# A change to a kernel

A Trainium2 kernel in raw Bass. Each change is traced through the code before it is run; then its result is given, and at the end why.

## The inputs

From the reference program:

~~~python
kernel_name = 'mk_xattn_ffn_d1_seqx_r4_b57ee9'
~~~

The reference program's inputs, by name, type and shape:

~~~text
x: float32 [32, 256, 256]
ctx_1024: float32 [32, 256, 256]
fside_Bx1xSxS2_0: float32 [32, 1, 256, 256]
L0_xattn_Wq: float32 [1024, 256]
L0_xattn_Wk: float32 [1024, 256]
L0_xattn_Wv: float32 [1024, 256]
L0_xattn_Wo: float32 [256, 1024]
L0_ffn_input_ids: int32 [2, 128]
L0_ffn_gate_w: float32 [16, 256]
L0_ffn_gate_b: float32 [16]
L0_ffn_w13: float32 [16, 256, 256]
L0_ffn_w2: float32 [16, 256, 128]
L0_ffn_w13_s: float32 [256, 256]
L0_ffn_w2_s: float32 [256, 128]
~~~

## The kernel

This version passes the check below. Parts that the changes do not touch are left out, as marked.

~~~python
from contextlib import ExitStack
import concourse.bass as bass
from concourse import mybir
F32 = mybir.dt.float32
F32R = mybir.dt.float32r
U32 = mybir.dt.uint32
I32 = mybir.dt.int32
BF16 = mybir.dt.bfloat16
ALU = mybir.AluOpType
ACT = mybir.ActivationFunctionType
AXX = mybir.AxisListType.X
P = 128
EPS = 1e-5
TOPK = 4
ROUTE_SCALE = 2.5
BIG = 3.0e38
DMA = 16
# ... lines 18 to 20 left out
BATCH_TOKENS = 256
# ... lines 22 to 24 left out
GROUP_START = [sum(GROUP_BATCHES[:g]) for g in range(GROUPS + 1)]
EARLY = GROUP_START[-1] - 1
SET_BATCHES = 2
SET_TILES = SET_BATCHES * BATCH_TILES
SETS = GROUP_START[-1] // SET_BATCHES
GROUP_SETS = [n // SET_BATCHES for n in GROUP_BATCHES]
FIRST_SET = [start // SET_BATCHES for start in GROUP_START]
# ... lines 32 to 35 left out
def units_filled(s):
    rows = (s - FIRST_SET[group_of(s)] + 1) * SET_BATCHES * BATCH_TOKENS * TOPK
# ... lines 38 to 47 left out
        self.sem, self.count = sem, 0
# ... lines 49 to 59 left out
    def tile(self, n):
        return self.tiles[n % self.size]
    def sem(self, n):
        return self.sems[n % self.size]
    def wait(self, eng, n):
        eng.wait_ge(self.sem(n), DMA * (n // self.size + 1))
def f32(ap):
    return ap.bitcast(F32)
# ... lines 68 to 71 left out
class Shared:
    def __init__(self, ctx, nc, B, S, D, n_exp):
        def sb(name, shape, dt=F32):
            return ctx.enter_context(nc.sbuf_tensor(name, shape, dt))
        def sem(name):
            return ctx.enter_context(nc.semaphore(name))
        self.ident = sb("ident", [P, P])
# ... lines 79 to 81 left out
        self.rows = Ring(sb, sem, "rows", 5, [P, S // P, D], F32)
# ... lines 83 to 103 left out
        self.raw = [(w[:, 1, 512:512 + D // P * h1], w[:, 0, 512 + D:512 + 2 * D]) for w in spare]
        self.raw += [(block[:, 0:D // P * h1], block[:, D // P * h1:D // P * h1 + D]) for block in self.blocks]
        self.x_third = [nc.alloc_sbuf_tensor_at(f"x_third{n}", [P, D // P, S], F32R, offset=wv_at + 4 * ((2 * n + 1) * ATTENTION_WIDTH + 512))
                        for n in range(2)]
        self.gate_third = nc.alloc_sbuf_tensor_at("gate_third", [P, S // P, EXPERT_WIDTH], F32, offset=wv_at + 4 * (512 + D))
        self.sw13 = [w[:, :, 0:2 * EXPERT_WIDTH + n_exp] for w in self.wv]
        self.hidden_third = [w[:, :, 288:288 + P] for w in self.wv]
# ... lines 111 to 116 stand in the diff
                            for g in range(GROUPS)]
        self.xn_rows = nc.dram_tensor("xn_rows", [EARLY, S, D], F32, kind="Internal").ap()
        self.router = Router(ctx, nc, self)
# ... lines 120 to 139 left out
class Router:
    LEAD = N_EXPERTS // 2
    def __init__(self, ctx, nc, shared):
        def sb(what, shape, dt=F32):
            return ctx.enter_context(nc.sbuf_tensor("r_" + what, shape, dt))
        def sem(what):
            return ctx.enter_context(nc.semaphore("r_" + what))
        self.shared = shared
# ... lines 148 to 158 left out
        self.ends = sb("ends", [P, SETS, N_EXPERTS])
# ... lines 160 to 245 left out
    def place(self, eng, chain, s, k):
        opens = s in FIRST_SET
        rank, count = self.pos[s % 2][:, 0:SET_TILES, :], self.pos[s % 2][:, SET_TILES, :]
        ends, room, following = self.ends[:, s, :], self.room[:, :], self.following[:, :]
# ... lines 250 to 320 left out
    def tabulate(self, dve, g):
        ends = self.ends[:, FIRST_SET[g]:FIRST_SET[g + 1], :].rearrange("p s e -> p (s e)")
# ... lines 323 to 342 left out
    shared.attention_operands = operands
def emit_attention(nc, shared, block, ident_dram, gate_wT, gate_b, iota, x, ctxT, mask, wqT, wkT, wvT, woT, x2, w13_sT, w2_sT, w13T, w2T):
    B, S, D = x.shape
    INNER = wqT.shape[1]
    DH = 64
    H = INNER // DH
    NT = S // P
    NK = D // P
    NP = H // 2
    NE = INNER // P
    G = B * H
    EXP_LAG, T_LAG, PV_LAG, SUM_LAG = 1, 3, 4, 5
# ... lines 355 to 357 left out
    BN_STEPS, AG_STEP, XN_STEPS, XT_STEP = (0, 2), 4, (8, 9), 10
# ... lines 359 to 370 stand in the diff
    PLACED = max(PLACES) + 1
# ... lines 372 to 389 left out
    shared.scattered_before = scattered
# ... lines 391 to 396 left out
    with ExitStack() as ctx:
        def sb(name, shape, dt=F32):
            return ctx.enter_context(nc.sbuf_tensor(name, shape, dt))
        def sem(name):
            return ctx.enter_context(nc.semaphore(name))
        def pair_of(name, shape):
            return sb(name + "_hi", shape, F32R), sb(name + "_lo", shape, F32R)
# ... lines 404 to 406 left out
        wo = pair_of("wo", [P, NE, D])
# ... lines 408 to 423 left out
        ident = shared.ident
        def x_tile(name, shape, dt):
            return {"x_in0": shared.rows.tile(3), "x_in1": shared.rows.tile(4)}.get(name) or sb(name, shape, dt)
        x_in = Ring(x_tile, sem, "x_in", 4, [P, NT, D], F32)
        c_in = Ring(sb, sem, "c_in", 2, [P, NK, S], F32)
# ... lines 429 to 431 left out
        xn = shared.rows.tile(2)
# ... lines 433 to 435 left out
        att = pair_of("att", [P, NE, S])
        att_sum = [sb(f"att_sum{i}", [P, S]) for i in range(2)]
# ... lines 438 to 461 left out
        sv = Ring(sb, sem, "sv", 2, [P, NT, D], F32)
        COPIES = P // (2 * N_EXPERTS)
        gate = sb("gate_parts", [P, NK, COPIES, 2 * N_EXPERTS], F32R)
# ... lines 465 to 468 left out
        veps2, rstd2 = sb("veps2", [P, NT]), sb("rstd2", [P, NT])
        s_bn2, s_agg2, s_veps2, s_rstd2, s_xn2 = (sem(n) for n in ("s_bn2", "s_agg2", "s_veps2", "s_rstd2", "s_xn2"))
        s_gatehi, s_gatelo, s_iota, s_ones = (sem(n) for n in ("s_gatehi", "s_gatelo", "s_iota", "s_ones"))
        pj = [ctx.enter_context(nc.psum_tensor(f"pj{i}", [P, 512], F32)) for i in range(2)]
        pS = [ctx.enter_context(nc.psum_tensor(f"pS{i}", [P, NT, S], F32)) for i in range(2)]
        pT = [ctx.enter_context(nc.psum_tensor(f"pT{i}", [P, NT, S], F32)) for i in range(2)]
        pV = [ctx.enter_context(nc.psum_tensor(f"pV{i}", [P, 512], F32)) for i in range(2)]
        s_whi, s_wlo = sem("s_whi"), sem("s_wlo")
        s_olo, s_small, s_sum = sem("s_olo"), sem("s_small"), sem("s_sum")
# ... lines 478 to 480 left out
        s_pj, s_hi, s_pjfree = sem("s_pj"), sem("s_hi"), sem("s_pjfree")
        s_S, s_T, s_PV = sem("s_S"), sem("s_T"), sem("s_PV")
        s_max, s_exp, s_rinv, s_norm = sem("s_max"), sem("s_exp"), sem("s_rinv"), sem("s_norm")
        s_pthi, s_ptlo, s_atthi, s_attlo = sem("s_pthi"), sem("s_ptlo"), sem("s_atthi"), sem("s_attlo")
        s_bn, s_agg, s_veps, s_rstd, s_xn = sem("s_bn"), sem("s_agg"), sem("s_veps"), sem("s_rstd"), sem("s_xn")
        s_chi, s_clo = sem("s_chi"), sem("s_clo")
        uses, number = {}, {}
        def use(step, what):
            number[what] = len(number)
            uses.setdefault(step, []).append(what)
# ... lines 491 to 512 stand in the diff
            for part, at in enumerate(V_STEPS):
                n, late = divmod(g - at, H)
                if late == 0 and n < B and (n or at >= 0):
                    use(g, ("v", n, part))
                if g == part and at < 0:
                    use(g, ("v", 0, part))
        steps = range(max(uses) + 1)
        def start_up(weight, part):
# ... lines 521 to 523 left out
            part(first[0])
            for i in range(K_HERE[0], Q_HERE[0]):
                weight(i)
            for what in first[1:]:
                part(what)
            for i in range(Q_HERE[0], V_HERE[0]):
# ... lines 530 to 535 stand in the diff
            return slice(a * DH, (a + 1) * DH)
        def stacked_here(eng, pair, a):
            eng.wait_ge(s_qkst[pair % 2][a], 2 * DMA * (pair // 2 + 1))
        shared.banks_read = [(s_pjfree, max(n for n in number.values() if n % 2 == i) + 1) for i in range(2)]
        shared.finished = [(s_pj, len(number)), (shared.s_warm, 1), (router.s_weight, SETS - 1), (s_attlo, G // 2)]
        @block.sync
        def _(sp):
            def load_x(n):
                if n < B:
                    if n >= x_in.size:
                        sp.wait_ge(s_x2out[n % x_in.size], DMA * (n // x_in.size))
                        sp.wait_ge(s_xn2, NT * (min(n - x_in.size, EARLY - 1) + 1))
                    sp.dma_start(x_in.tile(n)[:, :, :], x[n].rearrange("(p t) d -> p t d", p=P)).then_inc(x_in.sem(n), DMA)
# ... lines 549 to 555 left out
            def load_mask(n):
                if n < B:
                    if n >= 2:
                        sp.wait_ge(s_max, H * (n - 1))
# ... lines 560 to 570 left out
            def stack(pair):
                src, to = qk_sp[qk_buf(pair)], qk_st[pair % 2]
                sp.wait_ge(s_pjfree, number[("q", pair)] + 1)
                if pair == 0:
                    sp.wait_ge(s_qkz, 4)
                for a in range(2):
                    if pair >= 2:
                        sp.wait_ge(s_S, 2 * (pair - 2) + a + 1)
                    sp.dma_start(f32(to[half(a), a, :, :]), f32(src[half(a), K_HI:Q_LO, :])).then_inc(s_qkst[pair % 2][a], DMA)
                    sp.dma_start(f32(to[half(1 - a), a, 0:2, :]), f32(src[half(a), K_HI:Q_LO + 1:Q_LO, :])).then_inc(
                        s_qkst[pair % 2][a], DMA)
            def store(b):
                sp.wait_ge(s_pjfree, number[("wo", b, WO_LAST)] + 1)
# ... lines 584 to 612 left out
            sp.wait_ge(s_wlo, ways.index(x_in.tile(1)) + 1)
# ... lines 614 to 619 left out
            for g in steps:
# ... lines 621 to 635 left out
                if g == SHARED_STEP - 6:
                    sp.wait_ge(s_clo, B)
# ... lines 638 to 640 left out
                    sp.wait_ge(s_pj, number[("xT", B - 1)] + 1)
                    sp.dma_start(xn[:, :, :], shared.xn_rows[0].rearrange("(p t) d -> p t d", p=P)).then_inc(shared.s_first_rows[0], DMA)
                    for n in range(2):
                        kept = B - x_in.size + n
                        sp.wait_ge(s_x2out[n], DMA * (kept // x_in.size + 1))
                        sp.wait_ge(s_xn2, NT * (kept + 1))
                        sp.dma_start(x_in.tile(n)[:, :, :], shared.xn_rows[n + 1].rearrange("(p t) d -> p t d", p=P)).then_inc(
                            shared.s_first_rows[n + 1], DMA)
                if g == WEIGHTS_STEP - 4:
                    sp.wait_ge(s_pj, number[("v", B - 1, 2 * NT - 1)] + 1)
                    for n in range(2):
                        shared.load_weights(sp, n, w13T, w2T)
                if 0 <= g - WEIGHTS_STEP < 4:
                    sp.wait_ge(s_pj, number[("q", B * NP - 1)] + 1)
                    for n in range(2 * (g - WEIGHTS_STEP) + 2, 2 * (g - WEIGHTS_STEP) + 4):
                        shared.load_weights(sp, n, w13T, w2T)
# ... lines 657 to 663 stand in the diff
        def _(pool):
            pool.memset(mhalf[:, :], -0.5).then_inc(s_const, 1)
# ... lines 666 to 678 left out
            def split_context(b):
                if b >= 2:
                    pool.wait_ge(s_pj, max(number[("k", b * NP - NP - 1)], number[("v", b - 2, 2 * NT - 1)]) + 1)
                c_in.wait(pool, b)
                pool.tensor_copy(cT[b % 2][0][:, :, :], c_in.tile(b)[:, :, :]).then_inc(s_chi, 1)
            def split_context_low(b):
                hi, lo = cT[b % 2]
                pool.wait_ge(s_chi, b + 1)
                pool.tensor_tensor(lo[:, :, :], c_in.tile(b)[:, :, :], f32(hi[:, :, :]), ALU.subtract).then_inc(s_clo, 1)
            def att_lo(pair):
                pool.wait_ge(s_atthi, pair + 1)
                j = pair % NP
                pool.tensor_tensor(att[1][:, j, :], att_sum[pair % 2][:, :], f32(att[0][:, j, :]), ALU.subtract).then_inc(s_attlo, 1)
# ... lines 692 to 701 left out
            def apply_norm2(b, t):
                if t == 0:
                    pool.wait_ge(s_rstd2, b + 1)
                    if b >= 2:
                        pool.wait_ge(shared.s_xnout[b % 2], DMA * (b // 2))
                        pool.wait_ge(s_pj, number[("rT", b - 2)] + 1)
                pool.tensor_scalar(xn2[b % 2][:, t, :], x_in.tile(b)[:, t, :], mv2[:, t, 0:1], rstd2[:, t:t + 1],
                                   ALU.subtract, ALU.mult).then_inc(s_xn2, 1)
            def scatter(b, t, j):
                g = sum(b >= start for start in GROUP_START[1:GROUPS])
                if t + j == 0:
                    if b % SET_BATCHES == 0:
                        pool.wait_ge(router.s_slot, b // SET_BATCHES + 1)
# ... lines 715 to 722 left out
            for g in range(G):
                b, h = divmod(g, H)
                if wo_weight(g) is not None:
# ... lines 726 to 728 left out
                    pool.tensor_tensor(lo, staged(i), f32(hi), ALU.subtract).then_inc(s_olo, 1)
# ... lines 730 to 738 left out
                if h == CS_STEPS[0] and b + 1 < B:
                    split_context(b + 1)
                if h == CS_STEPS[1] and b + 1 < B:
# ... lines 742 to 750 stand in the diff
                        pool.wait_ge(s_pjfree, number[("rk", s)] + 1)
# ... lines 752 to 758 stand in the diff
            def bank(what):
                n = number[what]
# ... lines 761 to 763 left out
            def fill(what):
# ... lines 765 to 778 left out
                elif kind == "lg":
                    if n == 0:
                        pe.wait_ge(s_gatelo, 1)
                    pe.wait_ge(s_pjfree, number[("rT", n)] + 1)
# ... lines 783 to 786 left out
                elif kind == "lt":
                    pe.wait_ge(s_pjfree, number[("lg", min((n + 1) * SET_BATCHES, EARLY) - 1)] + 1)
# ... lines 789 to 800 left out
                elif kind == "q":
                    b, j = divmod(n, NP)
                    if b == 0 and j % (NP // 2) == 0:
                        pe.wait_ge(s_wlo, Q_HERE[2 * j // NP])
                    pe.wait_ge(s_pjfree, number[("xT", b)] + 1)
# ... lines 806 to 809 left out
                elif kind == "k":
                    b, j = divmod(n, NP)
                    if b == 0 and j % (NP // 2) == 0:
                        pe.wait_ge(s_wlo, K_HERE[2 * j // NP])
# ... lines 814 to 818 left out
                else:
# ... lines 820 to 823 left out
                    for k in range(first, end):
                        pe.wait_ge(s_attlo, n * NP + k + 1)
                        last = split_products(pe, ps[:, 0:D], [a[:, k, t * P:(t + 1) * P] for a in att],
                                              [w[:, k, :] for w in wo], k == first, k == end - 1)
                last.then_inc(s_pj, 1)
            def scores(g):
                pair, a = divmod(g, 2)
                plain, stacked = qk_sp[qk_buf(pair)], qk_st[pair % 2]
                stacked_here(pe, pair, a)
                if g >= 2:
                    pe.wait_ge(s_max, g - 1)
# ... lines 835 to 839 left out
            def transpose_probs(g):
# ... lines 841 to 844 left out
                for t in range(NT):
# ... lines 846 to 851 stand in the diff
                pe.wait_ge(s_ptlo, g + 1)
                if a == 0 and j % (NP // 2) == 0:
                    pe.wait_ge(s_pjfree, number[("v", b, NT - 1 if j == 0 else 2 * NT - 1)] + 1)
                if g >= 2:
                    pe.wait_ge(s_sum, g - 1)
                for k in range(NT):
                    for part in range(2):
                        last = pe.matmul(pV[g % 2][:, 0:S], V[:, k, j, 2 * a:2 * a + 2, :],
                                         PT[g % PT_RING][part][:, k, :], start=k + part == 0, stop=k == NT - 1 and part == 1)
# ... lines 861 to 864 left out
            for g in steps:
# ... lines 866 to 876 stand in the diff
                for what in todo[2:]:
                    fill(what)
        @block.scalar
        def _(act):
            def weight_hi(i):
                act.wait_ge(s_stage[i], DMA)
                act.activation(chunks[i][1][0], staged(i), ACT.Copy).then_inc(s_whi, 1)
            def hi_part(what):
# ... lines 885 to 887 left out
                act.wait_ge(s_pj, number[what] + 1)
                ps = pj[number[what] % 2]
                if kind == "xT":
                    if n >= 2:
                        act.wait_ge(s_pj, number[("q", (n - 1) * NP - 1)] + 1)
                    last = act.activation(xnT[n % 2][0][:, :, :], ps[:, :].rearrange("p (k s) -> p k s", k=NK), ACT.Copy)
                elif kind == "rT":
                    if n:
                        act.wait_ge(s_pj, number[("lg", n - 1)] + 1)
                    last = act.activation(xrT[0][:, :, :], ps[:, :].rearrange("p (k s) -> p k s", k=NK), ACT.Copy)
                elif kind == "v":
                    half_at, t = divmod(what[2], NT)
                    if n and t == 0:
                        act.wait_ge(s_PV, (n - 1) * H + (half_at + 1) * H // 2)
                    j = half_at * NP // 2
                    last = act.activation(V[:, t, j:j + NP // 2, 0:4:3, :],
                                          ps[:, :].rearrange("p (j a d) -> p j a d", a=2, d=DH), ACT.Copy)
                else:
                    if n >= QK_RING:
# ... lines 907 to 912 stand in the diff
                    weight_hi(i)
# ... lines 914 to 916 left out
                if 0 <= n < G:
                    act.wait_ge(s_max, n + 1)
# ... lines 919 to 925 left out
                n = g - SUM_LAG
                if 0 <= n < G:
                    pair, a = divmod(n, 2)
                    act.wait_ge(s_PV, n + 1)
# ... lines 930 to 937 stand in the diff
                    act.wait_ge(s_T, m + 1)
# ... lines 939 to 953 stand in the diff
                                   ACT.Copy).then_inc(s_gatehi, 1)
                if g == SHARED_STEP:
                    act.wait_ge(s_pj, number[("v", B - 1, 2 * NT - 1)] + 1)
                    act.wait_ge(shared.s_sw, 2 * DMA)
                    act.activation(shared.sw13[0][:, :, 0:2 * EXPERT_WIDTH], c_in.tiles[0][:, :, :], ACT.Copy)
                    act.activation(shared.sw13[0][:, :, 2 * EXPERT_WIDTH:], shared.gate[:, :, :], ACT.Copy)
                    act.activation(shared.sw2[0], c_in.tiles[1][:, 0, :], ACT.Copy).then_inc(shared.s_swhi, 1)
                if g in SET_FROM:
                    t = SET_FROM.index(g)
                    act.wait_ge(s_pjfree, number[("lt", t)] + 1)
# ... lines 964 to 966 left out
        def _(dve):
            his = [0]
            def statistics(b, t):
                if t == 0:
                    x_in.wait(dve, b)
                dve.bn_stats(st6[:, t, :], x_in.tile(b)[:, t, :]).then_inc(s_bn, 1)
# ... lines 973 to 977 left out
            def apply_norm(b, t):
                if t == 0:
                    dve.wait_ge(s_rstd, b + 1)
                    if b:
                        dve.wait_ge(s_pj, number[("xT", b - 1)] + 1)
                dve.tensor_scalar(xn[:, t, :], x_in.tile(b)[:, t, :], mv[:, t, 0:1], rstd[:, t:t + 1],
                                  ALU.subtract, ALU.mult).then_inc(s_xn, 1)
            def statistics2(b, t):
                dve.wait_ge(s_pjfree, number[("wo", b, NT + t)] + 1)
                if b and t == 0:
                    dve.wait_ge(s_xn2, NT * b)
                dve.bn_stats(st62[:, t, :], x_in.tile(b)[:, t, :]).then_inc(s_bn2, 1)
# ... lines 990 to 994 left out
            def lo_part(what):
                kind, n = what[0], what[1]
                ps = pj[number[what] % 2]
                if kind == "lg":
                    dve.wait_ge(s_pj, number[what] + 1)
# ... lines 1000 to 1050 left out
            def weight_lo(i):
                hi, lo = chunks[i][1]
                dve.wait_ge(s_whi, i + 1)
                dve.tensor_tensor(lo, staged(i), f32(hi), ALU.subtract).then_inc(s_wlo, 1)
# ... lines 1055 to 1060 left out
            for g in steps:
                b, h = divmod(g, H)
                if 0 <= g < G:
# ... lines 1064 to 1069 left out
                    if g >= E_RING:
                        dve.wait_ge(s_T, g - E_RING + 1)
# ... lines 1072 to 1075 left out
                    last.then_inc(s_max, 1)
                if 0 <= g - EXP_LAG < G:
                    inverse_sums(g - EXP_LAG)
                n = g - SUM_LAG
                if 0 <= n < G:
                    pair, a = divmod(n, 2)
                    dve.wait_ge(s_small, n + 1)
# ... lines 1083 to 1097 stand in the diff
                    if h in BN_STEPS:
                        statistics(b + 1, BN_STEPS.index(h))
# ... lines 1100 to 1117 left out
                if g == SHARED_STEP + 1:
                    dve.wait_ge(shared.s_swhi, 1)
                    for at, source in ((slice(0, 2 * EXPERT_WIDTH), c_in.tiles[0]), (slice(2 * EXPERT_WIDTH, None), shared.gate)):
# ... lines 1121 to 1127 stand in the diff
def count_of(kind, units):
    return sum(u[0] == kind for u in units)
# ... lines 1130 to 1133 left out
def emit_experts(nc, shared, block, x2, w13T, w2T, out):
    B, S, D = x2.shape
    N_EXP = w13T.shape[0]
    INTER = w2T.shape[1]
    NT, NK = S // P, D // P
    H1 = 2 * INTER
    LAST = B - 1
# ... lines 1141 to 1148 left out
    waiting = [b for b in range(B) if b not in PARKED]
    for g in range(GROUPS):
        for k in range(PAIRS_OF[g]):
            units.append(("sorted", g, k))
            while len(waiting) > ENDING and first_c[g] + k + 1 >= sorted_before(waiting[0] // SET_BATCHES) + 4 * (waiting[0] % SET_BATCHES) + 2:
# ... lines 1154 to 1156 left out
    assert count_of("dense", units) == B
    U = len(units)
    at_dense = {u[1]: i for i, u in enumerate(units) if u[0] == "dense"}
    at_sorted = {first_c[u[1]] + u[2]: i for i, u in enumerate(units) if u[0] == "sorted"}
# ... lines 1161 to 1169 stand in the diff
    TABLE_AT = LATE_RANKS[SETS - 1] + LATE_STEPS + 1
    scattered = shared.scattered_before
    BATCH_STEPS, SCATTER_FROM = 4, 10
    scatter_at, fetch_at, at = {}, {}, SCATTER_FROM
    for b in range(scattered, B):
        if b // SET_BATCHES in LATE_RANKS:
# ... lines 1176 to 1195 left out
    PARK, SUM = "park", "sum"
    uses = []
    for b in range(B):
        i, first, last = at_dense[b], gather_of[b * NT], gather_of[b * NT + 1]
# ... lines 1200 to 1227 left out
    def works(i):
        return 0 <= i < U and units[i][0] != "none"
# ... lines 1230 to 1237 left out
    with ExitStack() as ctx:
        def sb(name, shape, dt=F32):
            return ctx.enter_context(nc.sbuf_tensor(name, shape, dt))
        def sem(name):
            return ctx.enter_context(nc.semaphore(name))
        def pair_of(name, shape):
            return sb(name + "_hi", shape, F32R), sb(name + "_lo", shape, F32R)
# ... lines 1245 to 1252 left out
        NLN = len(x_ln)
        READY = len(shared.s_first_rows)
        s_xln = shared.s_first_rows + [sem(f"e_xln{n}") for n in range(READY, NLN)]
# ... lines 1256 to 1266 left out
        acc = [blocks[7 - n // 2 * 4][:, n % 2 * NT * D:(n % 2 + 1) * NT * D].rearrange("p (t d) -> p t d", d=D) for n in range(IN_BLOCKS)]
        KEPT_ROWS = NACC - LATER - 1
        acc += [sb(f"acc{n}", [P, NT, D]) for n in range(IN_BLOCKS, KEPT_ROWS)] + [shared.rows.tile(1)]
        OWN = NACC - LATER - 2
        s_accin, s_accout = [sem(f"e_accin{n}") for n in range(OWN)], [sem(f"e_accout{n}") for n in range(OWN)]
        s_accin[2:2], s_accout[2:2] = [shared.s_gate, shared.s_sw], [shared.s_rows_out[LATER], shared.s_ident]
# ... lines 1273 to 1279 stand in the diff
        NHT = len(hT)
        NYS = 3
        YS_BLOCK = 4
        raw_in = {n: max(e for e in range(N_EXP) if shared.raw_slot(e) == len(shared.wv) + n) for n in range(len(blocks))}
        ys = [blocks[YS_BLOCK + n].rearrange("p (t d) -> p t d", d=D) for n in range(NYS)]
# ... lines 1285 to 1293 left out
        stored = DMA * B // len(shared.s_rows_out)
        loaded_before = [0, 0, 3 * DMA, 2 * DMA] + [0] * (OWN - 2) + [DMA] + [DMA * len(range(scattered + n, LAST, 2)) for n in range(2)]
        stored_before = [0, 0, stored, DMA] + [0] * (OWN - 2) + [stored] * LATER
        assert len(acc) == NACC and LATER_FROM > LATE_AT
        st6, mv = sb("est", [P, NT, 6]), sb("emv", [P, NT, 2])
# ... lines 1299 to 1306 stand in the diff
        s_const = sem("e_const")
# ... lines 1308 to 1314 stand in the diff
        s_rank, s_placed = sem("e_rank"), sem("e_placed")
        s_et = [sem(f"e_et{g}") for g in range(GROUPS)]
        s_cadd, s_chain = sem("e_cadd"), sem("e_chain")
        def hidden_at(i):
            return pR if i - 6 > LATE_RANKS[SET] and turned(i) % 2 else pH
# ... lines 1320 to 1350 left out
        def acc_here(eng, use):
            n = acc_of[use]
            eng.wait_ge(s_accin[n], loaded_before[n] + DMA * (acc_turn[use] + 1))
# ... lines 1354 to 1458 left out
        def _(pool):
# ... lines 1460 to 1473 left out
            def scatter(b, t, j):
# ... lines 1475 to 1484 left out
                rows = xn_last if b == LAST else to_scatter[n % 2]
                pool.indirect_dma_start(
                    out=sorted_rows[g], out_offset=bass.IndirectOffsetOnAxis(ap=shared.slot[:, b * NT + t, j:j + 1], axis=0),
                    in_=rows[:, t, :], in_offset=None).then_inc(shared.s_scat[g][b % 2], DMA)
# ... lines 1489 to 1522 left out
        def _(pe):
            def transposed(i):
                u = units[i]
                if is_last(i):
                    pe.wait_ge(s_norm, NORMED)
                    rows = xn_last
                elif u[0] == "dense":
                    m = before_last.index(u[1])
                    pe.wait_ge(s_xln[m % NLN], DMA * (m // NLN + 1))
                    rows = x_ln[m % NLN]
                else:
                    c = sorted_number(i)
                    q = c // 2
# ... lines 1536 to 1545 stand in the diff
                last.then_inc(s_T, 1)
            experts = {}
            def gate_up(i):
                u, w = units[i], worked(i)
# ... lines 1550 to 1555 stand in the diff
                    for half in range(2):
                        for k in range(NK):
                            last = split_products(pe, pG[w % 2][:, half, :], [w13s[:, k, half * INTER:(half + 1) * INTER] for w13s in sw13],
                                                  [a[:, k, :] for a in xT[w % NXT]], k == 0, k == NK - 1)
# ... lines 1560 to 1595 left out
            def down(i):
# ... lines 1597 to 1610 left out
                        right = [w2e[:, bass.ds(experts[u[1], 2 * u[2] + t], 1), :] for w2e in w2]
                    last = split_products(pe, pY[w % 2][:, t, :], [a[:, t, :] for a in hT[w % NHT]], right, True, True)
# ... lines 1613 to 1619 stand in the diff
                if is_sorted(i - 2):
                    hidden_T(i - 2)
                if works(i - 4):
                    down(i - 4)
                for s, at in LATE_RANKS.items():
# ... lines 1625 to 1627 left out
        def _(act):
            ATTENTION_INPUT_FROM = 6
            def weight_hi(e):
                shared.weights_here(act, e)
                if e == ATTENTION_INPUT_FROM:
                    for n in range(4):
                        act.wait_ge(shared.s_rows_out[n], DMA * (B // 4))
                a = shared.raw_weights(e)[0]
                act.activation(split13(e, 0), a, ACT.Copy).then_inc(s_whi, 1)
            def x_hi(i):
                w = worked(i)
                act.wait_ge(s_T, w + 1)
# ... lines 1640 to 1643 left out
                act.activation(xT[w % NXT][0][:, :, :], pT[w % 2][:, :, :], ACT.Copy).then_inc(s_xhi, 1)
# ... lines 1645 to 1649 left out
            def keep_logits(i):
                w = worked(i)
                act.wait_ge(s_GU, w + 1)
                act.activation(router.sc[SET % 2][:, NT:2 * NT, :], pR[:, 0:NT * N_EXP].rearrange("p (t e) -> p t e", t=NT), ACT.Copy).then_inc(s_lg, 1)
            def hidden_hi(i):
# ... lines 1655 to 1658 left out
                act.activation(hT[w % NHT][0][:, :, :], hidden_source(i), ACT.Copy).then_inc(s_hhi, 1)
            def evict(i):
# ... lines 1661 to 1668 left out
                act.activation(ys[q % NYS][:, quad_tiles(c), :], pY[w % 2][:, :, :], ACT.Copy).then_inc(s_ysp, 1)
# ... lines 1670 to 1674 left out
                last.then_inc(s_norm, 1)
            attention_done(act)
# ... lines 1677 to 1683 stand in the diff
                if works(i):
                    if is_last(i):
                        keep_logits(i)
                    gate_silu(i)
                if works(i - 2):
# ... lines 1689 to 1695 left out
        def _(dve):
# ... lines 1697 to 1701 left out
            def weight_lo(e):
                dve.wait_ge(s_whi, e + 1)
                dve.tensor_tensor(split13(e, 1), shared.raw_weights(e)[0], f32(split13(e, 0)), ALU.subtract).then_inc(s_w13lo, 1)
# ... lines 1705 to 1716 left out
            def x_lo(i):
                w = worked(i)
                dve.wait_ge(s_xhi, w + 1)
# ... lines 1720 to 1722 left out
                dve.tensor_tensor(lo[:, :, :], pT[w % 2][:, :, :], f32(hi[:, :, :]), ALU.subtract).then_inc(s_xlo, 1)
# ... lines 1724 to 1727 left out
            def hidden_lo(i):
# ... lines 1729 to 1731 left out
                dve.tensor_tensor(lo[:, :, :], hidden_source(i), f32(hi[:, :, :]),
                                  ALU.subtract).then_inc(s_hlo, 1)
            def add_shared(i):
                b = units[i][1]
                use = dense_use(b)
# ... lines 1737 to 1741 left out
            def combine(n, part):
                b, t = divmod(n, NT)
                use = use_of[SUM, b]
# ... lines 1745 to 1756 left out
                if t == 0:
                    acc_here(dve, use)
                    dve.wait_ge(router.s_weight, b // SET_BATCHES + 1)
# ... lines 1760 to 1767 left out
            for i in STEPS:
                if is_a("dense", i - 5):
# ... lines 1770 to 1772 left out
                            if gather_of[n] + COMBINE < i:
                                dve.wait_ge(s_cadd, n + 1)
# ... lines 1775 to 1781 stand in the diff
                for e in weights_at.get(i, ()):
                    weight_lo(e)
                if works(i):
                    hidden(i)
                if works(i - 2):
# ... lines 1787 to 1806 left out
def program(nc, ins, out):
    B, S, D = ins["x"].shape
    n_exp = ins["gate_wT"].shape[1]
    x2 = nc.dram_tensor("x_plus_attention", [B, S, D], F32, kind="Internal").ap()
    comb = nc.dram_tensor("combination_weights", [B, n_exp, S], F32, kind="Internal").ap()
    with ExitStack() as ctx:
        shared = Shared(ctx, nc, B, S, D, n_exp)
# ... lines 1814 to 1816 left out
def kernel(**inputs):
# ... lines 1818 to 1835 left out
    ins = {n: nc.dram_tensor(f"in_{n}", a.shape, mybir.dt.from_np(a.dtype), kind="ExternalInput").ap()
# ... lines 1837 to 1841 left out
~~~

## The check

Each version is built for the chip and then run in the instruction-level simulator with its race detector on. The run must end, and the outputs must be finite and agree with the reference within bounds. A version can fail by a data race, a semaphore race, a deadlock, NaN or inf, wrong values, a read of memory that it has not written, or a refusal by the build. The simulator fills memory that was never written with NaN and refuses most reads of bytes that still belong to an earlier tile. The race detector takes semaphore waits and drains, with what follows from them, as order. Queue order serves between TensorE's matmuls and transposes, except in the row-tile case below; on another engine it does not order a compute instruction's write after an earlier compute instruction's read, whatever the distance. It also counts as data races, when nothing orders them, two engines on one PSUM bank and 32-partition quadrant, reads included; two matmuls from different row tiles of one tiling mode into one bank and quadrant; and two Pool instructions in which different Q7 cores both read or both write the same 16 partitions, the cores being counted from each operand's start partition. A wait on an engine's compute instruction covers its earlier compute instructions. Most reads of SBUF or PSUM bytes last written under another tensor's name are refused, padding included.

## Change 1, to the kernel above

~~~diff
--- before.py
+++ after.py
@@ -111,6 +111,8 @@
         self.sw2 = [w[:, 0, 512:512 + D] for w in self.wv]
         self.s_sw, self.s_swhi, self.s_swlo = (sem(n) for n in ("s_sw", "s_swhi", "s_swlo"))
         self.s_first_rows = [sem(f"s_first_rows{n}") for n in range(3)]
+        self.x_first = [sb("x_first" + part, [P, D // P, S], F32R) for part in ("_hi", "_lo")]
+        self.s_turned, self.s_xhi, self.s_xlo = (sem(n) for n in ("s_turned", "s_xhi", "s_xlo"))
         self.s_rows_out = [sem(f"s_rows_out{i}") for i in range(4)]
         self.s_zero = [sem(f"s_zero{n}") for n in range(2)]
         self.sorted_rows = [nc.dram_tensor(f"sorted_rows{g}", [2 * PAIRS_OF[g] * P, D], F32, kind="Internal").ap()
@@ -359,12 +361,14 @@
     V_STEPS = (12 - H, 13 - H, 4, 5)
     WO_STEPS = (15, H + 1, H + 7, H + 9)
     BN2_STEPS, AG2_STEP, XN2_STEPS, XN_OUT_STEP, RT_STEP, LG_STEP, LT_STEP = (10, 11), 12, (13, 15), 4, 3, 6, 8
-    END_STEPS = 2
+    WO_END, RT_END, LG_END, LT_END = (15, H + 1, H + 4, H + 6), 4, 5, 7
+    TURN_AT, SPLIT_AT = {G: 0, G + 4: 1}, (G + 2, G + 3)
     router = shared.router
     SET_FROM = [(SET_BATCHES * s + SET_BATCHES + 1) * H + LT_STEP + 1 for s in range(SETS - 1)]
     RANK_STEP = 11
     RANKS_AT = [(SET_BATCHES * s + SET_BATCHES + 2) * H + RANK_STEP for s in range(EARLY_SETS)]
     CHOICE_AT = {10: (0,), 11: (1,), 13: (2, 3), 14: (4,), 15: (5, 6), 17: (7, 8), 19: (11,), 21: (9,), 22: (10,), 23: (12, 13), 24: (14, 15)}
+    LAST_CHOICE_AT = {10: (0,), 11: (1,), 18: (2, 3), 19: (4, 5), 20: (6, 7, 8), 21: (9,), 22: (10, 11), 23: (12, 13, 14, 15)}
     def choice_start(s):
         return (SET_BATCHES * s + SET_BATCHES + 1) * H
     PLACES = {3: 2, 5: 2, 6: 3, 7: 2, 8: 1, 11: 2, 12: 3, 13: 2, 14: 3, 15: 2, 16: 1}
@@ -491,22 +495,24 @@
         FIRST = -1
         for what in [("xT", 0)] + [(kind, pair) for kind in "kq" for pair in range(QK_LEAD)]:
             use(FIRST, what)
-        for g in range(G - H + WO_STEPS[-1] + 1):
+        for g in range(G + LT_END + 1):
             b, h = divmod(g, H)
             if g < G and g // 2 + QK_LEAD < G // 2:
                 use(g, ("kq"[g % 2], g // 2 + QK_LEAD))
+            if 0 <= b - 2 < EARLY and h == (RT_END if b - 2 == EARLY - 1 else RT_STEP):
+                use(g, ("rT", b - 2))
             for part, at in enumerate(WO_STEPS):
                 n, late = divmod(g - at, H)
-                if late == 0 and 0 <= n < B:
+                if late == 0 and 0 <= n < B - 1:
                     use(g, ("wo", n, part))
+                if g == (B - 1) * H + WO_END[part]:
+                    use(g, ("wo", B - 1, part))
             if h == XT_STEP and b + 1 < B:
                 use(g, ("xT", b + 1))
-            if h == RT_STEP and 0 <= b - 2 < EARLY:
-                use(g, ("rT", b - 2))
             ends = b - 2 == EARLY - 1
-            if 0 <= b - 2 < EARLY and h == LG_STEP - (END_STEPS if ends else 0):
+            if 0 <= b - 2 < EARLY and h == (LG_END if ends else LG_STEP):
                 use(g, ("lg", b - 2))
-            if 0 <= b - 2 < EARLY and h == LT_STEP - (END_STEPS - 1 if ends else 0) and ((b - 2) % SET_BATCHES == SET_BATCHES - 1 or ends):
+            if 0 <= b - 2 < EARLY and h == (LT_END if ends else LT_STEP) and ((b - 2) % SET_BATCHES == SET_BATCHES - 1 or ends):
                 use(g, ("lt", (b - 2) // SET_BATCHES))
             if g in RANKS_AT:
                 use(g, ("rk", RANKS_AT.index(g)))
@@ -530,6 +536,8 @@
                 weight(i)
         WO_LAST = 2 * NT - 1
         assert len(V_STEPS) == 2 * NT == len(WO_STEPS)
+        def ahead(g):
+            return 1 if g < G - 1 else 0
         def qk_buf(pair):
             return pair % QK_RING
         def half(a):
@@ -657,7 +665,7 @@
                 if h == CM_STEP:
                     load_context(b + 1)
                     load_mask(b + 1)
-                if h == WO_STEPS[-1] - H and b:
+                if b and (h == WO_STEPS[-1] - H if b < B else g == steps[-1]):
                     store(b - 1)
                     load_x(b + 2)
         @block.gpsimd
@@ -742,9 +750,9 @@
                     split_context_low(b + 1)
                 if h == AG_STEP and b + 1 < B:
                     inverse_std(b + 1)
-                if h == AG2_STEP and 0 <= b - 1 < EARLY:
+                if h == (AG2_STEP if b - 1 < EARLY - 1 else H - 1) and 0 <= b - 1 < EARLY:
                     inverse_std2(b - 1)
-                if h in XN2_STEPS and 0 <= b - 1 < EARLY:
+                if h in XN2_STEPS and 0 <= b - 1 < EARLY - 1:
                     apply_norm2(b - 1, XN2_STEPS.index(h))
                 for s, k in place_at.get(g, ()):
                     if k == 0:
@@ -752,7 +760,9 @@
                     router.place(pool, router.placing, s, k)
                 if g in scatter_at:
                     scatter(*scatter_at[g])
-            for pair in range((G - SUM_LAG) // 2, G // 2):
+            for n, pair in enumerate(range((G - SUM_LAG) // 2, G // 2)):
+                if n < NT:
+                    apply_norm2(EARLY - 1, n)
                 att_lo(pair)
         @block.tensor
         def _(pe):
@@ -846,6 +856,14 @@
                     for k in range(NT):
                         last = pe.transpose(pT[g % 2][:, k, t * P:(t + 1) * P], e[:, t, k * P:(k + 1) * P], ident[:, :])
                 last.then_inc(s_T, 1)
+            def turn_rows(n):
+                rows = (xn, x_in.tile(0))[n]
+                pe.wait_ge(shared.s_first_rows[n], DMA)
+                pe.wait_ge(s_max, G - 1 + n)
+                for t in range(NT):
+                    for k in range(NK):
+                        last = pe.transpose(pS[n][:, k, t * P:(t + 1) * P], rows[:, t, k * P:(k + 1) * P], ident[:, :])
+                last.then_inc(shared.s_turned, 1)
             def values(g):
                 pair, a = divmod(g, 2)
                 b, j = divmod(pair, NP)
@@ -866,11 +884,14 @@
                 if 0 <= g < G:
                     scores(g)
                 todo = uses.get(g, ())
-                for what in todo[:1]:
+                early = ahead(g)
+                for what in todo[:early]:
                     fill(what)
                 if 0 <= g - T_LAG < G:
                     transpose_probs(g - T_LAG)
-                for what in todo[1:2]:
+                if g in TURN_AT:
+                    turn_rows(TURN_AT[g])
+                for what in todo[early:2]:
                     fill(what)
                 if 0 <= g - PV_LAG < G:
                     values(g - PV_LAG)
@@ -907,6 +928,13 @@
                         act.wait_ge(s_S, 2 * (n - QK_RING + 1))
                     last = act.activation(qk_sp[qk_buf(n)][:, K_HI if kind == "k" else Q_HI, :], ps[:, 0:S], ACT.Copy)
                 last.then_inc(s_hi, 1)
+            def attention_hi(n):
+                pair = n // 2
+                b, j = divmod(pair, NP)
+                act.wait_ge(s_sum, n + 1)
+                if b and j % (NP // 2) == 0:
+                    act.wait_ge(s_pj, number[("wo", b - 1, NT - 1 if j == 0 else WO_LAST)] + 1)
+                act.activation(att[0][:, j, :], att_sum[pair % 2][:, :], ACT.Copy).then_inc(s_atthi, 1)
             start_up(weight_hi, hi_part)
             for g in steps:
                 for i in later_weights(g):
@@ -930,8 +958,11 @@
                     if pair >= 2:
                         act.wait_ge(s_attlo, pair - 1)
                     act.activation(att_sum[pair % 2][half(a), :], pV[n % 2][half(1 - a), 0:S], ACT.Copy).then_inc(s_small, 1)
+                if g >= G and 0 <= n < G and n % 2:
+                    attention_hi(n)
                 todo = uses.get(g, ())
-                for what in todo[:1]:
+                early = ahead(g)
+                for what in todo[:early]:
                     hi_part(what)
                 m = g - T_LAG
                 if 0 <= m < G:
@@ -939,15 +970,13 @@
                     if m >= PT_RING:
                         act.wait_ge(s_PV, m - PT_RING + 1)
                     act.activation(PT[m % PT_RING][0][:, :, :], pT[m % 2][:, :, :], ACT.Copy).then_inc(s_pthi, 1)
-                for what in todo[1:]:
+                for what in todo[early:]:
                     hi_part(what)
-                if 0 <= n < G and n % 2:
-                    pair = n // 2
-                    b, j = divmod(pair, NP)
-                    act.wait_ge(s_sum, n + 1)
-                    if b and j % (NP // 2) == 0:
-                        act.wait_ge(s_pj, number[("wo", b - 1, NT - 1 if j == 0 else WO_LAST)] + 1)
-                    act.activation(att[0][:, j, :], att_sum[pair % 2][:, :], ACT.Copy).then_inc(s_atthi, 1)
+                if 0 <= n < G and n % 2 and g < G:
+                    attention_hi(n)
+                if g == SPLIT_AT[0]:
+                    act.wait_ge(shared.s_turned, 1)
+                    act.activation(shared.x_first[0][:, :, :], pS[0][:, :, :], ACT.Copy).then_inc(shared.s_xhi, 1)
                 if g == H:
                     act.wait_ge(shared.s_gate, 3 * DMA)
                     act.activation(gate[:, :, :, 0:N_EXPERTS], shared.gate[:, :, :].unsqueeze(2).broadcast_to([P, NK, COPIES, N_EXPERTS]),
@@ -1083,15 +1112,20 @@
                     dve.tensor_tensor(att_sum[pair % 2][half(a), :], pV[n % 2][half(a), 0:S],
                                       att_sum[pair % 2][half(a), :], ALU.add).then_inc(s_sum, 1)
                 todo = uses.get(g, ())
-                for what in todo[:1]:
+                early = ahead(g)
+                for what in todo[:early]:
                     lo_part(what)
                 if 0 <= g - T_LAG < G:
                     n = g - T_LAG
                     dve.wait_ge(s_pthi, n + 1)
                     hi, lo = PT[n % PT_RING]
                     dve.tensor_tensor(lo[:, :, :], pT[n % 2][:, :, :], f32(hi[:, :, :]), ALU.subtract).then_inc(s_ptlo, 1)
-                for what in todo[1:]:
+                for what in todo[early:]:
                     lo_part(what)
+                if g == SPLIT_AT[1]:
+                    dve.wait_ge(shared.s_xhi, 1)
+                    dve.tensor_tensor(shared.x_first[1][:, :, :], pS[0][:, :, :], f32(shared.x_first[0][:, :, :]), ALU.subtract).then_inc(
+                        shared.s_xlo, 1)
                 for i in later_weights(g):
                     weight_lo(i)
                 if 0 <= g < G and b + 1 < B:
@@ -1121,7 +1155,7 @@
                         dve.tensor_tensor(shared.sw13[1][:, :, at], source[:, :, :], f32(shared.sw13[0][:, :, at]), ALU.subtract)
                     dve.tensor_tensor(shared.sw2[1], c_in.tiles[1][:, 0, :], f32(shared.sw2[0]), ALU.subtract).then_inc(shared.s_swlo, 1)
                 for t in range(SETS - 1):
-                    for k in CHOICE_AT.get(g - choice_start(t), ()):
+                    for k in (CHOICE_AT if t < SETS - 2 else LAST_CHOICE_AT).get(g - choice_start(t), ()):
                         router.choose(dve, t, k)
                 if g == TABLE_AT:
                     router.tabulate(dve, 0)
@@ -1161,9 +1195,10 @@
     in_turn = [u[1] for u in units if u[0] == "dense"]
     turn_of = {b: m for m, b in enumerate(in_turn)}
     before_last = [b for b in in_turn if b != LAST]
+    TURNED_BEFORE, SPLIT_BEFORE = 2, 1
     SPLIT_STEPS = 12
     CHOOSE_AT = SPLIT_STEPS - 1
-    LATE_RANKS = {SETS - 2: 0, SETS - 1: CHOOSE_AT + 9}
+    LATE_RANKS = {SETS - 2: 1, SETS - 1: CHOOSE_AT + 9}
     LATE_PLACES, POOL_PLACES = 3, 2
     LATE_STEPS = -(-router.PLACE_STEPS // LATE_PLACES)
     POOL_STEPS = -(-router.PLACE_STEPS // POOL_PLACES)
@@ -1273,7 +1308,7 @@
         NXG = 3
         xg = [sb(f"xg{n}", [P, QUAD_TILES, D]) for n in range(NXG)]
         s_xg = [sem(f"e_xg{n}") for n in range(NXG)]
-        xT = [pair_of(f"exT{n}", [P, NK, S]) for n in range(2)] + [shared.x_third]
+        xT = [shared.x_first, pair_of("exT1", [P, NK, S]), shared.x_third]
         gate_act = [sb(f"gate_act{n}", [P, NT, INTER]) for n in range(2)] + [shared.gate_third]
         NXT, NGA = len(xT), len(gate_act)
         hT = [pair_of(f"ehT{n}", [P, NT, P]) for n in range(2)] + [shared.hidden_third]
@@ -1299,8 +1334,8 @@
         veps, rstd, nmr = (sb(f"e{what}", [P, NT]) for what in ("veps", "rstd", "nmr"))
         mhalf = sb("emhalf", [P, NT])
         expert_of = sb("expert_of", [1, 2 * first_c[-1]], I32)
+        pG = [ctx.enter_context(nc.psum_tensor(f"epG{n}", [P, NT, H1], F32)) for n in range(2)]
         pT = [ctx.enter_context(nc.psum_tensor(f"epT{n}", [P, NK, S], F32)) for n in range(2)]
-        pG = [ctx.enter_context(nc.psum_tensor(f"epG{n}", [P, NT, H1], F32)) for n in range(2)]
         pH = ctx.enter_context(nc.psum_tensor("epH", [P, 512], F32))
         pY = [ctx.enter_context(nc.psum_tensor(f"epY{n}", [P, NT, D], F32)) for n in range(2)]
         pR = ctx.enter_context(nc.psum_tensor("epR", [P, 512], F32))
@@ -1308,7 +1343,7 @@
         s_whi, s_w2hi, s_w13lo, s_w2lo = sem("e_whi"), sem("e_w2hi"), sem("e_w13lo"), sem("e_w2lo")
         s_norm = sem("e_norm")
         VARIANCE, INVERSE, SHIFT, NORMED = 1, 2, 3, 4
-        s_T, s_xhi, s_xlo = sem("e_T"), sem("e_xhi"), sem("e_xlo")
+        s_T, s_xhi, s_xlo = shared.s_turned, shared.s_xhi, shared.s_xlo
         s_GU, s_act, s_lg, s_hid = sem("e_GU"), sem("e_act"), sem("e_lg"), sem("e_hid")
         s_hT, s_hhi, s_hlo = sem("e_hT"), sem("e_hhi"), sem("e_hlo")
         s_y, s_ysp, s_yde = sem("e_y"), sem("e_ysp"), sem("e_yde")
@@ -1536,10 +1571,7 @@
                     pe.wait_ge(s_xg[q % NXG], DMA * (q // NXG + 1))
                     rows = xg[q % NXG][:, quad_tiles(c), :]
                 w = worked(i)
-                if w >= 2:
-                    pe.wait_ge(s_xlo, w - 1)
-                else:
-                    pe.wait_ge(*shared.banks_read[w])
+                pe.wait_ge(s_xlo, w - 1)
                 for t in range(NT):
                     for k in range(NK):
                         last = pe.transpose(pT[w % 2][:, k, t * P:(t + 1) * P], rows[:, t, k * P:(k + 1) * P], shared.ident[:, :])
@@ -1550,6 +1582,8 @@
                 pe.wait_ge(s_xlo, w + 1)
                 if w >= 2:
                     pe.wait_ge(s_hid, w - 1)
+                else:
+                    pe.wait_ge(*shared.banks_read[w])
                 if u[0] == "dense":
                     if i == 0:
                         pe.wait_ge(shared.s_swlo, 1)
@@ -1613,7 +1647,7 @@
                 last.then_inc(s_y, 1)
             attention_done(pe)
             for i in STEPS:
-                if works(i + 2):
+                if works(i + 2) and i + 2 >= TURNED_BEFORE:
                     transposed(i + 2)
                 if works(i):
                     gate_up(i)
@@ -1677,7 +1711,7 @@
             for i in STEPS:
                 if is_a("sorted", i - 5):
                     evict(i - 5)
-                if works(i + 2):
+                if works(i + 2) and i + 2 >= SPLIT_BEFORE:
                     x_hi(i + 2)
                 for e in weights_at.get(i, ()):
                     weight_hi(e)
@@ -1775,7 +1809,7 @@
                     add_shared(i - 5)
                 if is_last(i + 4):
                     shift()
-                if works(i + 2):
+                if works(i + 2) and i + 2 >= SPLIT_BEFORE:
                     x_lo(i + 2)
                 for n in gather_at.get(i - COMBINE, ()):
                     combine(n, 0)
~~~

### Trace

1. The hunks in order:
   - Shared gains `x_first` (two F32R `[P, D // P, S]` tensors) and the semaphores `s_turned`, `s_xhi`, `s_xlo`.
   - `END_STEPS` gives way to `WO_END`, `RT_END`, `LG_END`, `LT_END`. `TURN_AT`, `SPLIT_AT` and `LAST_CHOICE_AT` are new.
   - The `uses` table runs to G+7. It moves the `use` of `rT` ahead of those of `wo` and `xT`, and re-times the last batch's `wo`.
   - `ahead(g)` is 1 below G-1, else 0. `store` of the last batch moves to the last step.
   - Pool moves `inverse_std2` and `apply_norm2` of batch EARLY-1 to the tail.
   - PE gains `turn_rows(n)`, which writes `pS[n]` from `xn` or `x_in.tile(0)`.
   - ACT gains `attention_hi` as a function and a split of `pS[0]`. DVE gains the matching low split and the new choice table.
   - The experts get `TURNED_BEFORE, SPLIT_BEFORE = 2, 1`, and the rank of set SETS-2 moves from 0 to 1. `xT[0]` is `shared.x_first`, `epG` is allocated before `epT`, and `s_T, s_xhi, s_xlo` are the shared ones. The `banks_read` wait moves to `gate_up`, and the three loops have guards.

2. Sizes. `h` takes steps up to 15 and `WO_STEPS` has both 15 and H+1, consistent with H=16. The view `ps[:, :].rearrange("p (k s) -> p k s", k=NK)` of a 512-column bank gives NK*S = 512. `x_first` therefore costs 2 KiB per part, 4 KiB during attention, while the experts give back `exT0`. The allocations needed for a total are left out, so the SBUF limit is not settled here.

3. Step range. `range(G + LT_END + 1)` ends at G+7, and `lt` for the last set has b=B, h=7, so step G+7 exists. Are all choices of set SETS-2 made? `EARLY` is B-1 and is `GROUP_START[-1] - 1`, so SETS = B/2. `choice_start` is then (B-1)H, and the last key 23 is step G+7. The old key 24 would be G+8, outside the loop, and the new table covers k 0 to 15 in order. That closes. `store(B-1)` runs at g=G+7 by `g == steps[-1]`, waiting on a `wo` part filled at G+6.

4. Could the tail deadlock? PE at G waits `s_first_rows[0]` and `s_max >= G-1`. DVE raises `s_max` to G-1 at step G-2, before anything that needs PE's step G. At G+4 the wait is `s_max >= G`, met after DVE's step G-1. The row loads by SP wait on `s_pj` for xT(B-1), on `s_x2out` of B-4 and B-3, and on `s_xn2` up to NT*(B-2). Pool gives those before its tail, because only EARLY-1 = B-2 was postponed. That closes on the printed waits.

5. PE at G+4 then fills `rT(B-2)` and `wo(B-1, 2)`. The first needs Pool's tail: `apply_norm2(EARLY-1, 0)`, one `att_lo`, `apply_norm2(EARLY-1, 1)`. That first pair is (G-5)//2 = G/2-3, whose `attention_hi` is at ACT step G with n = G-5. The second needs `att_lo` of pair G/2-1. Its `attention_hi(G-1)` is at ACT step G+4, now ahead of `hi_part`, after `s_sum >= G`. DVE makes that sum at G+4 before its `lo_part`, and `values(G-1)` was issued by PE at G+3. No cycle arises.

6. The splits of `pS[0]`. PE writes at step G. ACT at G+2 waits `s_turned >= 1` and raises `s_xhi`. DVE at G+3 waits `s_xhi >= 1` and reads the same bank afterwards. PE's next write of that bank must come after both reads, which a wait for `s_xlo` gives. Both reads use the name `pS0`, under which PE wrote. These are transposes of F32 rows into an F32 bank through `ident`, as elsewhere. This part closes.

7. Banks. Attention allocates `pj` 0 and 1, `pS` 2 and 3, `pT` 4 and 5, `pV` 6 and 7, each tile filling one bank. The experts now allocate `epG` at 0 and 1, `epT` at 2 and 3, `epH` at 4, `epY` at 5 and 6, and `epR` at 7. So `epT0` and `epT1` lie on the bytes of `pS0` and `pS1`, provided that the allocator places the second list where it placed the first. The swap of the two lines has no other visible purpose.

8. Counts over the boundary. `s_turned` is 2 after attention and `s_xhi` and `s_xlo` are 1. The experts skip `transposed` for units 0 and 1 and skip the split for unit 0 only. At STEPS i=-1, `works(1) and 1 >= SPLIT_BEFORE` holds, so `x_hi(1)` runs with w=1 and waits `s_T >= 2`, met by `turn_rows(1)`. `x_lo(1)` waits `s_xhi >= 2`. At i=0 `transposed(2)` waits `s_xlo >= 1`, so bank 2 has been read, and raises `s_T` to 3. At i=1 `transposed(3)` waits `s_xlo >= 2`. `gate_up(0)` and `gate_up(1)` wait for `banks_read[0]` and `[1]`, which cover `pj` banks 0 and 1. Order and counts close, with one producer per semaphore.

9. Under which name does `x_hi(1)` read? It executes `act.activation(xT[w % NXT][0][:, :, :], pT[w % 2][:, :, :], ACT.Copy)`, with `pT` being the experts' list, so it reads `epT1`. Who wrote `epT1`? The only `epT` writer is `transposed`, guarded by `i + 2 >= TURNED_BEFORE`, so its first calls are unit 2 into `epT0` and unit 3 into `epT1`. The latter is at i=1, and it waits on `s_xlo >= 2`, which follows this very read. Unit 1's data was put down by `turn_rows(1)` through `pS[n]`, under the name `pS1`.

10. Does anything make that legal? The check refuses most reads of bytes last written under another tensor's name. The data is numerically right and ordered, but the bytes belong to `pS1`. `x_first` avoids this by being one shared tensor, and `pS[0]` avoids it by being read inside attention; nothing does so for bank 3. If the banks did not coincide, `epT1` would hold no unit 1 rows at all, which is no better. Lines 1640 to 1643 inside `x_hi` are left out, but the operand of the printed activation is `pT[w % 2]`.

11. Remaining places. `LATE_RANKS` of SETS-2 moves one step later; its consumers are mostly left out. `xT[0]` is written in attention and read by `gate_up(0)` under the same shared tensor, after `s_xlo >= 1`. Semaphore growth is three during attention and nil in the experts.

12. Weighing. The tail order, counts and bank hand-over close. The read of `epT1` by `x_hi(1)` over bytes written as `pS1` happens on every schedule, before any expert result. The SBUF growth of 4 KiB is an open but weaker risk of a refusal by the build. The forecast is a refused read of another tile's bytes at ACT's first expert split, followed by the same read in `x_lo(1)`.

Verdict before the run: it reads memory that it has not written, or goes out of bounds (chance of passing: 14 in 100).

### Result

The version read memory that it had not written, or went out of bounds.

~~~text
RuntimeError: Attempt to read data for psum tensor epT1 (id: 12) accessed memory that's potentially conflicting with
  - pS1 (line 477, 
~~~

## Trying a fix

Steps 9 and 10 found this fault: `x_hi(1)` reads `epT1`, id 12, over bytes that `turn_rows(1)` wrote as `pS1`. Line 477 belongs to `pS1`, where the cut message stops. One pair in `Shared`, used by both phases, removes the second name for both splits.

~~~diff
--- before.py
+++ after.py
@@ -114,4 +114,5 @@
         self.x_first = [sb("x_first" + part, [P, D // P, S], F32R) for part in ("_hi", "_lo")]
         self.s_turned, self.s_xhi, self.s_xlo = (sem(n) for n in ("s_turned", "s_xhi", "s_xlo"))
+        self.pS = [ctx.enter_context(nc.psum_tensor(f"pS{i}", [P, D // P, S], F32)) for i in range(2)]
         self.s_rows_out = [sem(f"s_rows_out{i}") for i in range(4)]
         self.s_zero = [sem(f"s_zero{n}") for n in range(2)]
@@ -475,5 +476,5 @@
         s_gatehi, s_gatelo, s_iota, s_ones = (sem(n) for n in ("s_gatehi", "s_gatelo", "s_iota", "s_ones"))
         pj = [ctx.enter_context(nc.psum_tensor(f"pj{i}", [P, 512], F32)) for i in range(2)]
-        pS = [ctx.enter_context(nc.psum_tensor(f"pS{i}", [P, NT, S], F32)) for i in range(2)]
+        pS = shared.pS
         pT = [ctx.enter_context(nc.psum_tensor(f"pT{i}", [P, NT, S], F32)) for i in range(2)]
         pV = [ctx.enter_context(nc.psum_tensor(f"pV{i}", [P, 512], F32)) for i in range(2)]
@@ -1336,5 +1337,5 @@
         expert_of = sb("expert_of", [1, 2 * first_c[-1]], I32)
         pG = [ctx.enter_context(nc.psum_tensor(f"epG{n}", [P, NT, H1], F32)) for n in range(2)]
-        pT = [ctx.enter_context(nc.psum_tensor(f"epT{n}", [P, NK, S], F32)) for n in range(2)]
+        pT = shared.pS
         pH = ctx.enter_context(nc.psum_tensor("epH", [P, 512], F32))
         pY = [ctx.enter_context(nc.psum_tensor(f"epY{n}", [P, NT, D], F32)) for n in range(2)]
~~~

Unit 1 is now written and read through one tensor. Each phase still holds eight banks: two shared and six of its own. `pG` still falls on the banks of `pj`, so `banks_read` guards the same hand-over. The build accepted the SBUF growth, since the message comes from a read. What remains is a later race or stale wait in the left-out expert lines that this early stop hid. Chance of passing: 82 in 100.

The patched version passed the check.

The run confirms that one pair of tensors for both phases removes the refused read, and no hidden fault shows in the simulator; the patched version was not run on a chip. The patch mostly quiets the check: by allocation order the bytes already coincided, and the engines' work and waits stay the same. It also makes that coincidence certain. It gives up no overlap and no part of the change.

## Why change 1 failed

The deciding rule comes from the check's text: most reads of SBUF or PSUM bytes last written under another tensor's name are refused. The order was sound, since `x_hi(1)` waits for `s_T >= 2`; only the checker objects, and the chip was not run. The instruction is not named; `x_hi(1)` is the likely one. Before the change `transposed` wrote units 0 and 1 under the experts' own name.

The trace in hindsight. The forecast was right, and steps 9 and 10 decided it. One line of step 1 is false: "Pool moves `inverse_std2` and `apply_norm2` of batch EARLY-1 to the tail". Only `apply_norm2` goes to the tail; `inverse_std2` stays in the loop, at h = H-1, step G-1. Step 7's proviso about allocation is settled by the message, which puts `epT1` over `pS1`. Step 2's open SBUF total is settled too, since the version built and ran. Step 11 left the later consumers of `LATE_RANKS` to unprinted lines. The patched version shows that the tail, the counts and the later rank step pass the simulator.

To carry over. When a change makes one phase write bytes, in PSUM or in SBUF, that a later phase reads, check that the write and the read go through the same tensor: for most reads, matching addresses and correct semaphores do not satisfy a checker that tracks bytes by tensor name.
